# A change to a kernel

A Trainium2 kernel in raw Bass. Each change is traced through the code before it is run; then its result is given, and at the end why.

## The inputs

The reference program's inputs, by name, type and shape:

~~~text
x: float32 [4, 256, 128]
ctx_1024: float32 [4, 512, 128]
L0_xattn_ln_m_g: float32 [128]
L0_xattn_ln_m_b: float32 [128]
L0_xattn_ln_l_g: float32 [128]
L0_xattn_ln_l_b: float32 [128]
L0_xattn_Wq: float32 [128, 1024]
L0_xattn_Wkv: float32 [128, 2048]
L0_xattn_Wout: float32 [1024, 128]
L0_ffn_w_gate: float32 [8, 128]
L0_ffn_w_in: float32 [8, 512, 128]
L0_ffn_w_out: float32 [8, 128, 512]
L1_xattn_q_w: float32 [128, 128]
L1_xattn_k_w: float32 [128, 128]
L1_xattn_norm_w: float32 [128]
L1_xattn_gate_w: float32 [128, 128]
L1_xattn_gate_b: float32 [128]
L1_ffn_router_w: float32 [8, 128]
L1_ffn_router_b: float32 [8]
L1_ffn_w1: float32 [8, 512, 128]
L1_ffn_b1: float32 [8, 512]
L1_ffn_w2: float32 [8, 128, 512]
L1_ffn_b2: float32 [8, 128]
L1_ffn_ln_w: float32 [128]
L1_ffn_ln_b: float32 [128]
~~~

## The kernel

This version passes the check below. Parts that the changes do not touch are left out, as marked.

~~~python
import concourse.bass as bass
from concourse import mybir
from contextlib import ExitStack
B, SQ, SC, D = 4, 256, 512, 128
P = 128
NT = B * SQ // P
CT = SC // P
QT = SQ // P
KT = CT + QT
NK = KT * P
HEADS, DH = 16, 64
NPAIR = HEADS // 2
FIRST_PAIRS = 2
WARM_UP = 28
# ... lines 15 to 20 stand in the diff
LN2_EPS = 1e-12
HEAD_SCALE = DH ** -0.5
SCALE1 = D ** -0.5
MASKED = -1e30
def transformer_program(nc, A, out):
# ... lines 26 to 30 left out
    with ctx:
        def sb(name, shape, dt=F32):
            return ctx.enter_context(nc.sbuf_tensor(name, shape, dt))
        def sem(name):
            return ctx.enter_context(nc.semaphore(name))
# ... lines 36 to 41 left out
        x_cur = sb("x_cur", [P, NT, D])
        ctx_sb = sb("ctx_sb", [P, B, CT, D])
        ln_rows = sb("ln_rows", [P, 4, D])
        kvf = sb("kvf", [P, B, KT, D])
# ... lines 46 to 67 left out
        var_e = sb("var_e", [P, B * KT])
        rstd = sb("rstd", [P, B * KT])
        rstd2 = sb("rstd2", [P, NT])
        tmp8 = sb("tmp8", [P, NT])
        w_in_sb = sb("w_in_sb", [P, E, FT, D])
        w_out_sb = w0[:, :].rearrange("p (e f) -> p e f", e=E)
        woT = sb("woT", [P, 2, FT, D])
        moe0h = sb("moe0h", [P, E, D], F16)
        moe0l = sb("moe0l", [P, E, D], F16)
        small = sb("small", [E, 2 * D])
        wgT = sb("wgT", [P, 2, E])
        b1n = sb("b1n", [E * FT, P])
        b1T = sb("b1T", [P, E * FT])
        b1c = sb("b1c", [P, 2, FT])
        xn = sb("xn", [P, NT, D])
        xT = sb("xT", [P, NT * P])
        logits = sb("logits", [P, NT, E])
        top8 = sb("top8", [P, NT, 8])
# ... lines 86 to 92 stand in the diff
        rb_row = sb("rb_row", [P, E])
        qk1w = sb("qk1w", [P, 3, D])
        A1 = sb("A1", [P, D])
        gwT = sb("gwT", [P, D])
        kv32 = kv[:, :, :].rearrange("p a n -> p (a n)").bitcast(F32)
        ctxT = kv32[:, 0:B * SC].rearrange("p (b n) -> p b n", b=B)
# ... lines 99 to 102 left out
        w1n = sb("w1n", [P, 2, FT, D])
        w2n = sb("w2n", [P, 2, FF])
        w1Th = sb("w1Th", [P, 2, FF], F16)
        w1Tl = sb("w1Tl", [P, 2, FF], F16)
        w2Th = sb("w2Th", [P, 2, FT * D], F16)
# ... lines 108 to 114 stand in the diff
        xb = sb("xb", [P, NT, D])
        acc4 = sb("acc4", [P, NT, D])
        ps = ctx.enter_context(nc.psum_tensor("ps", [P, 8, 512], F32))
        def bank(i, lo=0, hi=512):
            return ps[:, i, lo:hi]
        S_PS = [ps[:, 0:2, :].rearrange("p a n -> p (a n)"), ps[:, 2:4, :].rearrange("p a n -> p (a n)")]
        PT_PS = ps[:, 4:6, :].rearrange("p a n -> p (a n)")
        U_BANKS = (2, 3, 6)
# ... lines 123 to 126 left out
        d_x, d_w_first, d_w_rest, d_ln = (sem(n) for n in ("d_x", "d_w_first", "d_w_rest", "d_ln"))
        d_ctx = [sem(f"d_ctx{b}") for b in range(B)]
        d_win, d_wo0, d_small, d_rows1, d_qk1w = (sem(n) for n in ("d_win", "d_wo0", "d_small", "d_rows1", "d_qk1w"))
        d_w1 = [sem("d_w1a"), sem("d_w1b")]
        d_w2 = [sem("d_w2a"), sem("d_w2b")]
        d_out = sem("d_out")
        s_const, s_v, s_xcur = sem("s_const"), sem("s_v"), sem("s_xcur")
        s_ve, s_r1, s_we, s_r2 = (sem(n) for n in ("s_ve", "s_r1", "s_we", "s_r2"))
        s_kv0, s_xhat, s_gm, s_kv, s_kvh, s_kvl = (sem(n) for n in ("s_kv0", "s_xhat", "s_gm", "s_kv", "s_kvh", "s_kvl"))
        def key_tiles(u):
            return CT + 1 + u % 2
# ... lines 138 to 142 left out
        s_wT_mm, s_wT, s_ab_mm, s_abh, s_abl = (sem(n) for n in ("s_wT_mm", "s_wT", "s_ab_mm", "s_abh", "s_abl"))
        s_kt_mm, s_kth, s_ktl = (sem(n) for n in ("s_kt_mm", "s_kth", "s_ktl"))
        s_ab, s_qk, s_qkh, s_qkl = (sem(n) for n in ("s_ab", "s_qk", "s_qkh", "s_qkl"))
        s_S, s_max, s_exp, s_T, s_pth, s_ptl = (sem(n) for n in ("s_S", "s_max", "s_exp", "s_T", "s_pth", "s_ptl"))
        s_Y, s_yh, s_yl, s_O, s_rden, s_acc = (sem(n) for n in ("s_Y", "s_yh", "s_yl", "s_O", "s_rden", "s_acc"))
# ... lines 148 to 152 left out
        e0_wT, e0_m, e0_mc = (sem(n) for n in ("e0_wT", "e0_m", "e0_mc"))
        e0_wTc = sem("e0_wTc")
        c1_mm, c1_c = sem("c1_mm"), sem("c1_c")
        n_ve, n_r, n_xn, n_T, n_Tc = (sem(n) for n in ("n_ve", "n_r", "n_xn", "n_T", "n_Tc"))
        g_mm, g_d, g_e, g_ok = (sem(n) for n in ("g_mm", "g_d", "g_e", "g_ok"))
        e0_ml, e0_xh, e0_xl = sem("e0_ml"), sem("e0_xh"), sem("e0_xl")
        f0_mm, f0_c, f0_s, f0_p, f0_x = (sem(n) for n in ("f0_mm", "f0_c", "f0_s", "f0_p", "f0_x"))
        def bank0(t, c):
            return (4 + 2 * t + c) % 8
        l1_ve, l1_r, l1_we, l1_r2, l1_hid, l1_nrm = (sem(n) for n in ("l1_ve", "l1_r", "l1_we", "l1_r2", "l1_hid", "l1_nrm"))
        l1_T, l1_Tc, l1_z, l1_zb, l1_al, l1_q, l1_qc = (sem(n) for n in ("l1_T", "l1_Tc", "l1_z", "l1_zb", "l1_al", "l1_q", "l1_qc"))
        a_S, a_max, a_exp, a_T, a_Tc, a_O, a_fin = (sem(n) for n in ("a_S", "a_max", "a_exp", "a_T", "a_Tc", "a_O", "a_fin"))
# ... lines 165 to 171 stand in the diff
        @block.sync
        def _(sp):
            wout_v = A["L0_xattn_Wout"].rearrange("(a p) d -> p a d", p=P)
            for lo, hi, s in ((0, FIRST_PAIRS, d_w_first), (FIRST_PAIRS, NPAIR, d_w_rest)):
                if lo:
                    sp.wait_ge(d_x, 16)
                load(sp, wq_sb[:, lo * P:hi * P], A["L0_xattn_Wq"][:, lo * P:hi * P], s)
                wkv_v = A["L0_xattn_Wkv"].rearrange("p (a n) -> p a n", a=2)
                load(sp, wkv_sb.rearrange("p (a n) -> p a n", a=2)[:, :, lo * P:hi * P], wkv_v[:, :, lo * P:hi * P], s)
                load(sp, wout_sb[:, lo:hi, :], wout_v[:, lo:hi, :], s)
            sp.wait_ge(d_w_rest, 48)
            for i, name in enumerate(("L0_ffn_w_gate", "L1_ffn_router_w")):
                load(sp, small[:, i * D:(i + 1) * D], A[name], d_small)
# ... lines 185 to 211 left out
        def _(pool):
# ... lines 213 to 217 left out
            def rsqrt(dst, src, s):
                pool.tensor_tensor(dst, src, minus_half[:, 0:src.shape[1]], ALU.pow).then_inc(s, 1)
# ... lines 220 to 226 left out
            def first_rsqrt(b):
                pool.wait_ge(s_ve, b + 1)
                rsqrt(rstd[:, b * KT:(b + 1) * KT], var_e[:, b * KT:(b + 1) * KT], s_r1)
            def second_rsqrt(b):
                pool.wait_ge(s_we, b + 1)
                rsqrt(rstd2[:, QT * b:QT * b + QT], tmp8[:, QT * b:QT * b + QT], s_r2)
            def affine(b):
                parts = ((0, CT), (CT, KT))
                for k, (lo, hi) in enumerate(parts):
                    pool.wait_ge(s_xhat, 2 * b + k - 1)
                    v = kvf[:, b, lo:hi, :]
                    g = ln_rows[:, 2 * k, :].unsqueeze(1).broadcast_to([P, hi - lo, D])
                    pool.tensor_tensor(v, v, g, ALU.mult).then_inc(s_gm, 1)
                for k, (lo, hi) in enumerate(parts):
                    pool.wait_ge(s_gm, 2 * b + k - 1)
                    v = kvf[:, b, lo:hi, :]
                    h = ln_rows[:, 2 * k + 1, :].unsqueeze(1).broadcast_to([P, hi - lo, D])
                    pool.tensor_tensor(v, v, h, ALU.add).then_inc(s_kv, 1)
# ... lines 245 to 256 left out
            for b in range(B):
                pool.wait_ge(s_kvh, b + 1)
                pool.tensor_tensor(kvl[:, b, :, :], kvf[:, b, :, :], kvh[:, b, :, :], ALU.subtract).then_inc(s_kvl, 1)
# ... lines 260 to 267 left out
            for h in range(2, HEADS):
                head_weights(h)
            def rsqrt_half(c, src_sem, count, dst_sem, dst=rstd, src=var_e):
                pool.wait_ge(src_sem, count)
# ... lines 272 to 283 stand in the diff
            for t in range(4):
                add_scaled(t)
            rsqrt_half(0, l1_ve, 1, l1_r)
            add_scaled(4)
            add_scaled(5)
            rsqrt_half(0, l1_we, 1, l1_r2, rstd2, tmp8)
            add_scaled(6)
            add_scaled(7)
            rsqrt_half(1, l1_ve, 2, l1_r)
            rsqrt_half(1, l1_we, 2, l1_r2, rstd2, tmp8)
            for c in range(2):
                rsqrt_half(c, n_ve, 3 + c, n_r)
# ... lines 296 to 303 stand in the diff
            for b in range(B):
                load(act, ctx_sb[:, b, :, :], ctx_v[:, b, :, :], d_ctx[b])
                if b == 0:
                    for i, name in enumerate(("ln_m_g", "ln_m_b", "ln_l_g", "ln_l_b")):
                        load(act, ln_rows[:, i, :], A["L0_xattn_" + name].partition_broadcast(P), d_ln)
            def weights_T(p):
# ... lines 310 to 312 left out
                nc.scalar.copy(wqkvT[:, p % 2, :, :], bank(p % 2, 0, 384).rearrange("p (a n) -> p a n", a=3)).then_inc(s_wT, 1)
            def kv_high(b):
                wait_keys(act, b, 2)
                nc.scalar.copy(kvh[:, b, :, :], kvf[:, b, :, :]).then_inc(s_kvh, 1)
            def keys_T_high(b, k):
                act.wait_ge(s_kt_mm, 2 * b + k + 1)
                lo, hi = KEY_PARTS[k]
                nc.scalar.copy(kth[:, b, lo:hi], bank(7 - k, 0, hi - lo)).then_inc(s_kth, 1)
            weights_T(0)
            for p in range(NPAIR):
# ... lines 323 to 325 left out
                nc.scalar.copy(ab_all[:, 2 * p:2 * p + 2, 0::2, :], AB_PS[p % 2]).then_inc(s_abh, 1)
# ... lines 327 to 330 left out
            def probs_T_high(n, k, j):
                act.wait_ge(s_T, n * 2 + (j + 1))
                nc.scalar.copy(pth[:, k % 2, :, j * P:(j + 1) * P],
                               PT_PS[:, 0:NK].rearrange("p (i q) -> p i q", i=KT)).then_inc(s_pth, 1)
            def exponentials(n, k, j, first):
                act.wait_ge(s_max, n * 2 + (j + 1))
                if not first:
# ... lines 338 to 340 left out
            def queries_high(n, k):
                act.wait_ge(s_qk, n + 1)
                nc.scalar.activation(qkh[:, k % 2, :], QK_PS, ACT.Copy, scale=HEAD_SCALE).then_inc(s_qkh, 1)
            def attended_high(n, k):
                act.wait_ge(s_Y, n + 1)
                nc.scalar.copy(yh[:, k % 2, :], Y_PS).then_inc(s_yh, 1)
# ... lines 347 to 364 left out
            def w_out_T(e):
# ... lines 366 to 368 left out
                nc.scalar.copy(woT[:, e % 2, :, :], bank(e % 2).rearrange("p (t n) -> p t n", t=FT)).then_inc(e0_wTc, 1)
# ... lines 370 to 373 left out
            w_out_T(2)
            attended_high(ITEMS - 1, 7)
            for e in range(3, E):
                w_out_T(e)
# ... lines 378 to 387 stand in the diff
            nc.scalar.copy(A1[:, :], bank(6, 256, 384)).then_inc(c1_c, 1)
            def norm_T(i, c, src):
                act.wait_ge(n_T, i + 1)
                nc.scalar.copy(xT[:, 512 * c:512 * c + 512], src).then_inc(n_Tc, 1)
            def gate_tanh(k):
                act.wait_ge(g_d, k + 1)
                nc.scalar.activation(g12[:, 2, :], g12[:, 0, :], ACT.Tanh, scale=0.5).then_inc(g_e, 1)
            for c in range(2):
                norm_T(c, c, bank(c))
                act.wait_ge(n_Tc, c + 1)
# ... lines 398 to 410 stand in the diff
                act.wait_ge(l1_T, 2 * c + 2)
                nc.scalar.copy(normT[:, 512 * c:512 * c + 512], bank(7)).then_inc(l1_Tc, 1)
                act.wait_ge(l1_q, c + 1)
                nc.scalar.activation(q1T[:, 512 * c:512 * c + 512], bank(5), ACT.Copy, scale=SCALE1).then_inc(l1_qc, 1)
                act.wait_ge(l1_zb, c + 1)
                v = alpha[:, 4 * c:4 * c + 4, :]
                nc.scalar.activation(v, v, ACT.Tanh, scale=0.5).then_inc(l1_al, 1)
# ... lines 418 to 424 left out
            def probs_T1(u):
# ... lines 426 to 429 left out
                nc.scalar.copy(pt1[:, u % 2, 0:k, :], PT_PS[:, 0:k * P].rearrange("p (i q) -> p i q", i=k)).then_inc(a_Tc, 1)
            def x_high(c):
                act.wait_ge(n_Tc, 3 + c)
                nc.scalar.copy(xTh[:, 512 * c:512 * c + 512], xT[:, 512 * c:512 * c + 512]).then_inc(f1_xh, 1)
            def high_weights(e, s, w):
                act.wait_ge(f1_wT, e * 2 + (w + 1))
                nc.scalar.copy((w1Th, w2Th)[w][:, s, :], bank(w)).then_inc(f1_wh, 1)
            def biases(e, s):
                nc.scalar.copy(b1c[:, s, :], b1T[:, at(e * FT, FT)]).then_inc(f1_b1, 1)
            exp1(0)
            for u in range(NT - 1):
                exp1(u + 1)
                probs_T1(u)
            norm_T(2, 0, bank(1))
            x_high(0)
# ... lines 445 to 457 stand in the diff
                act.wait_ge(f1_b1, e + 1)
                hidden(e, s, 0, g, i == 0)
                if i == 0 and s == 0:
                    norm_T(3, 1, bank(7))
                    x_high(1)
                if i == 0 and s == 1:
                    act.wait_ge(f1_gT, 1)
                    nc.scalar.copy(gT[:, :], ps[0:NT * E, 7, 0:P]).then_inc(f1_gTc, 1)
# ... lines 466 to 477 left out
        def _(dve):
# ... lines 479 to 489 left out
            def variances(lo, hi, eps, s):
                settle()
                for i in range(lo, hi):
                    step(nc.vector.bn_aggr(mv[:, i, :], stats[:, i, :]))
                settle()
                nc.vector.tensor_scalar(var_e[:, lo:hi], mv[:, lo:hi, 1], eps, None, ALU.add).then_inc(s, 1)
            def key_stats(b):
                for j in range(QT):
                    stats_of(x_cur[:, QT * b + j, :], b * KT + CT + j)
                dve.wait_ge(d_ctx[b], 16)
                for i in range(CT):
                    stats_of(ctx_sb[:, b, i, :], b * KT + i)
                variances(b * KT, (b + 1) * KT, LN_EPS, s_ve)
            def latents_second_norm(b):
                k, t = b * KT + CT, tmp8[:, QT * b:QT * b + QT]
                dve.wait_ge(s_r1, b + 1)
                link(nc.vector.tensor_tensor(t, mv[:, k:k + QT, 1], rstd[:, k:k + QT], ALU.mult))
                link(nc.vector.tensor_tensor(t, t, rstd[:, k:k + QT], ALU.mult))
                nc.vector.tensor_scalar(t, t, LN_EPS, None, ALU.add).then_inc(s_we, 1)
            def latents_rstd(b):
                k = b * KT + CT
                dve.wait_ge(s_r2, b + 1)
                link(nc.vector.tensor_tensor(rstd[:, k:k + QT], rstd[:, k:k + QT], rstd2[:, QT * b:QT * b + QT], ALU.mult))
            def key_source(b, i):
                return ctx_sb[:, b, i, :] if i < CT else x_cur[:, QT * b + i - CT, :]
            def centre_first_keys():
                dve.wait_ge(d_ln, 64)
                for i in range(KT):
                    step(nc.vector.scalar_tensor_tensor(kvf[:, 0, i, :], key_source(0, i), mv[:, i, 0:1],
                                                        ln_rows[:, 2 * (i // CT), :], ALU.subtract, ALU.mult))
            def normalise_first_keys():
                def tile(i):
                    return nc.vector.scalar_tensor_tensor(kvf[:, 0, i, :], kvf[:, 0, i, :], rstd[:, i:i + 1],
                                                          ln_rows[:, 2 * (i // CT) + 1, :], ALU.mult, ALU.add)
                settle()
                for i in range(CT - 1):
                    tile(i)
                tile(CT - 1).then_inc(s_kv0, 1)
                latents_rstd(0)
                tile(CT)
                tile(CT + 1).then_inc(s_kv0, 1)
            def normalise_keys(b):
                def tile(i):
                    k = b * KT + i
                    return nc.vector.tensor_scalar(kvf[:, b, i, :], key_source(b, i), mv[:, k, 0:1], rstd[:, k:k + 1],
                                                   ALU.subtract, ALU.mult)
                for i in range(CT - 1):
                    tile(i)
                tile(CT - 1).then_inc(s_xhat, 1)
                latents_rstd(b)
                tile(CT)
                tile(CT + 1).then_inc(s_xhat, 1)
            def head_weights_low(p):
                dve.wait_ge(s_abh, p + 1)
                nc.vector.tensor_tensor(ab_all[:, 2 * p:2 * p + 2, 1::2, :], AB_PS[p % 2],
                                        ab_all[:, 2 * p:2 * p + 2, 0::2, :], ALU.subtract).then_inc(s_abl, 1)
# ... lines 546 to 548 left out
            def keys_part_low(b, k):
                dve.wait_ge(s_kth, 2 * b + k + 1)
                lo, hi = KEY_PARTS[k]
                nc.vector.tensor_tensor(ktl[:, b, lo:hi], bank(7 - k, 0, hi - lo), kth[:, b, lo:hi],
                                        ALU.subtract).then_inc(s_ktl, 1)
# ... lines 554 to 579 left out
            def maximum(n, j, first):
                dve.wait_ge(s_S, n * 2 + (j + 1))
                if not first:
# ... lines 583 to 585 left out
            def probs_T_low(n, k, j):
                dve.wait_ge(s_pth, n * 2 + (j + 1))
                q = slice(j * P, j * P + P)
                nc.vector.tensor_tensor(ptl[:, k % 2, :, q], PT_PS[:, 0:NK].rearrange("p (i q) -> p i q", i=KT),
                                        pth[:, k % 2, :, q], ALU.subtract).then_inc(s_ptl, 1)
            def attended_low(n, k):
                dve.wait_ge(s_yh, n + 1)
                nc.vector.tensor_tensor(yl[:, k % 2, :], Y_PS, yh[:, k % 2, :], ALU.subtract).then_inc(s_yl, 1)
            def queries_low(n, k):
                dve.wait_ge(s_qkh, n + 1)
                nc.vector.scalar_tensor_tensor(qkl[:, k % 2, :], QK_PS, HEAD_SCALE, qkh[:, k % 2, :],
                                               ALU.mult, ALU.subtract).then_inc(s_qkl, 1)
            def accumulate(n, k, first):
                b, d = k % B, slice(2 * (k % 8), 2 * (k % 8) + 2)
# ... lines 600 to 603 left out
                for j in range(QT):
                    if not first:
                        dve.wait_ge(s_acc, n * 2 + (j - 2 * B + 1))
                    t = x_cur[:, QT * b + j, :]
                    nc.vector.scalar_tensor_tensor(t, O_PS[:, j * P:(j + 1) * P], rden[:, 2 * (k % 8) + j, :], t,
                                                   ALU.mult, ALU.add).then_inc(s_acc, 1)
            def item(n, k, start=3, first=False, last=False):
# ... lines 611 to 619 left out
                if start >= 2:
                    accumulate(n - 2, (k - 2) % 8, first and k - 2 < B)
            queries_low(0, 0)
            for k in range(8):
                item(k, k, start=min(k, 3), first=True)
# ... lines 625 to 629 left out
            def half_variances(c, eps, s):
                variances(4 * c, 4 * c + 4, eps, s)
            def tile_pair_stats(n):
                dve.wait_ge(s_acc, 2 * n + 2)
                for j in range(QT):
                    stats_of(x_cur[:, QT * (n % B) + j, :], QT * (n % B) + j)
# ... lines 636 to 639 left out
            half_variances(0, LN_EPS, n_ve)
# ... lines 641 to 645 left out
            half_variances(1, LN_EPS, n_ve)
            def normalise(c, src, s):
                for t in range(4 * c, 4 * c + 4):
                    nc.vector.tensor_scalar(xn[:, t, :], src[:, t, :], mv[:, t, 0:1], rstd[:, t:t + 1],
                                            ALU.subtract, ALU.mult).then_inc(s, 1)
            for c in range(2):
                dve.wait_ge(n_r, c + 1)
                normalise(c, x_cur, n_xn)
            def route(k, lg):
                dve.wait_ge(g_mm, k + 1)
                if k:
                    dve.wait_ge(d_rows1, 80)
                    link(nc.vector.tensor_tensor(logits[:, :, :], lg, rb_row[:, :].unsqueeze(1).broadcast_to([P, NT, E]), ALU.add))
# ... lines 659 to 663 left out
                nc.vector.tensor_tensor(g12[:, 0, :], top8[:, :, 0], top8[:, :, 1], ALU.subtract).then_inc(g_d, 1)
# ... lines 665 to 667 left out
                step(nc.vector.tensor_scalar(g12[:, 0, :], g12[:, 2, :], 0.5, 0.5, ALU.mult, ALU.add))
                step(nc.vector.tensor_scalar(g12[:, 1, :], g12[:, 2, :], -0.5, 0.5, ALU.mult, ALU.add))
# ... lines 670 to 675 left out
                for r in range(2):
                    step(nc.vector.tensor_tensor(hit[:, r, :, :], hit[:, r, :, :],
                                                 g12[:, r, :].unsqueeze(2).broadcast_to([P, NT, E]), ALU.mult))
                settle()
                nc.vector.tensor_tensor(gates[:, :, :], hit[:, 0, :, :], hit[:, 1, :, :], ALU.add).then_inc(g_ok, 1)
                dve.wait_ge(g_ok, k + 1)
            for c in range(2):
                dve.wait_ge(e0_mc, c + 1)
                nc.vector.tensor_tensor(moe0l[:, 4 * c:4 * c + 4, :], bank(2 + c).rearrange("p (e n) -> p e n", e=4),
                                        moe0h[:, 4 * c:4 * c + 4, :], ALU.subtract).then_inc(e0_ml, 1)
            for c in range(2):
                v = slice(512 * c, 512 * c + 512)
                dve.wait_ge(e0_xh, c + 1)
                nc.vector.tensor_tensor(xTl[:, v], xT[:, v], xTh[:, v], ALU.subtract).then_inc(e0_xl, 1)
# ... lines 690 to 703 stand in the diff
            def summed_stats(t):
                dve.wait_ge(f0_x, t + 1)
                stats_of(x_cur[:, t, :], t)
            def rms(c):
                h, r = tmp8[:, 4 * c:4 * c + 4], rstd[:, 4 * c:4 * c + 4]
                dve.wait_ge(l1_r, c + 1)
                link(nc.vector.tensor_tensor(h, mv[:, 4 * c:4 * c + 4, 1], r, ALU.mult))
                link(nc.vector.tensor_tensor(h, h, r, ALU.mult))
                nc.vector.tensor_scalar(h, h, RMS_EPS, None, ALU.add).then_inc(l1_we, 1)
            def normed_half(c):
                normalise(c, x_cur, l1_hid)
                dve.wait_ge(l1_r2, c + 1)
                dve.wait_ge(l1_hid, 4 * c + 4)
                for t in range(4 * c, 4 * c + 4):
                    nc.vector.scalar_tensor_tensor(normed[:, t, :], xn[:, t, :], rstd2[:, t:t + 1], rows1[:, 0, :],
                                                   ALU.mult, ALU.mult).then_inc(l1_nrm, 1)
            def gate_bias(c):
                dve.wait_ge(l1_z, c + 1)
                nc.vector.tensor_tensor(alpha[:, 4 * c:4 * c + 4, :], bank(4).rearrange("p (t n) -> p t n", t=4),
                                        rows1[:, 1, :].unsqueeze(1).broadcast_to([P, 4, D]), ALU.add).then_inc(l1_zb, 1)
                v = x_cur[:, 4 * c:4 * c + 4, :]
                step(nc.vector.tensor_tensor(v, v, xn[:, 4 * c:4 * c + 4, :], ALU.add))
            def alpha_half(c):
                dve.wait_ge(l1_al, c + 1)
                v = alpha[:, 4 * c:4 * c + 4, :]
                step(nc.vector.tensor_scalar(v, v, 0.5, 0.5, ALU.mult, ALU.add))
# ... lines 730 to 736 left out
            half_variances(0, LN_EPS, l1_ve)
# ... lines 738 to 745 left out
            half_variances(1, LN_EPS, l1_ve)
# ... lines 747 to 750 left out
            def max1(u):
# ... lines 752 to 756 left out
                link(nc.vector.tensor_tensor(diagonal, diagonal, causal[:, :], ALU.add))
                nc.vector.tensor_reduce(neg_max[:, u % 2:u % 2 + 1], S_PS[u % 2][:, 0:n], op=ALU.max, axis=AX.X,
                                        negate=True).then_inc(a_max, 1)
            def finish1(u):
# ... lines 761 to 763 left out
                link(nc.vector.scalar_tensor_tensor(acc4[:, u, :], bank(6 + u % 2, 0, D), rden[:, u, :], xn[:, u, :],
                                                    ALU.mult, ALU.subtract))
                link(nc.vector.tensor_tensor(acc4[:, u, :], acc4[:, u, :], alpha[:, u, :], ALU.mult))
                nc.vector.tensor_tensor(x_cur[:, u, :], x_cur[:, u, :], acc4[:, u, :], ALU.add).then_inc(a_fin, 1)
                dve.wait_ge(a_fin, u + 1)
                stats_of(x_cur[:, u, :], u)
            def x_low(c):
                dve.wait_ge(f1_xh, c + 1)
                nc.vector.tensor_tensor(xTl[:, 512 * c:512 * c + 512], xT[:, 512 * c:512 * c + 512],
                                        xTh[:, 512 * c:512 * c + 512], ALU.subtract).then_inc(f1_xl, 1)
            def low_weights(e, s, w):
                hi, lo = ((w1Th, w1Tl), (w2Th, w2Tl))[w]
                dve.wait_ge(f1_wh, e * 2 + (w + 1))
                nc.vector.tensor_tensor(lo[:, s, :], bank(w), hi[:, s, :], ALU.subtract).then_inc(f1_wl, 1)
# ... lines 778 to 781 left out
            settle()
            for u in range(NT):
                if u + 2 < NT:
                    max1(u + 2)
# ... lines 786 to 791 stand in the diff
                if u == 4:
# ... lines 793 to 808 stand in the diff
                    if not first:
                        dve.wait_ge(f1_acc, e * 8 + (t - 7))
                    nc.vector.scalar_tensor_tensor(
                        acc4[:, t, :], bank(4 + q // 2, (q % 2) * D, (q % 2 + 1) * D), gates[:, t, at(e, 1)],
                        xn[:, t, :] if first else acc4[:, t, :], ALU.mult, ALU.add).then_inc(f1_acc, 1)
            def add_b2(c):
# ... lines 815 to 820 left out
                nc.vector.tensor_tensor(v, v, bank(7).rearrange("p (t n) -> p t n", t=4), ALU.add).then_inc(f1_b2c, 1)
                dve.wait_ge(f1_b2c, c + 1)
            def expert(e, s, i, last=False):
                static = i == 0
                low_hidden(e, 0, static)
                if static and s == 0:
                    x_low(1)
                else:
                    add_expert(e - 1, 1, static)
                if static and s == 1:
                    add_b2(0)
                    add_b2(1)
                if not last:
                    low_weights(e + 1, 1 - s, 0)
                    low_weights(e + 1, 1 - s, 1)
                low_hidden(e, 1, static)
                if static and s == 0:
# ... lines 838 to 844 stand in the diff
                expert(e, e, 0)
            for i in range(1, E // 2):
                for s in range(2):
                    expert(2 * i + s, s, i, last=2 * i + s == E - 1)
# ... lines 849 to 860 stand in the diff
            for t in range(4):
# ... lines 862 to 873 stand in the diff
            def transpose(dst, src):
                return nc.tensor.transpose(dst, src, ident[:, :])
            pe.wait_ge(s_const, 3)
            for i in range(WARM_UP):
# ... lines 878 to 888 left out
            def weights_AB(p):
# ... lines 890 to 892 left out
                for h in range(2):
                    r = slice(DH * h, DH * h + DH)
# ... lines 895 to 898 left out
            def keys_T(b):
                for k, (lo, hi) in enumerate(KEY_PARTS):
# ... lines 901 to 903 left out
                    for i in range(lo // P, hi // P):
                        last = transpose(bank(7 - k, i * P - lo, i * P - lo + P), kvf[:, b, i, :])
# ... lines 906 to 913 left out
            def queries(n, k, heads):
# ... lines 915 to 917 left out
                lat = slice(SC, NK)
# ... lines 919 to 921 left out
            def scores(n, k, j, first):
# ... lines 923 to 926 left out
                if not first:
                    pe.wait_ge(s_exp, n * 2 + (j - 1))
                q = slice(j * P, j * P + P)
                for w, keys, start in ((qkh, kth, True), (qkh, ktl, False), (qkl, kth, False)):
                    for lo, hi in ((0, 512), (512, NK)):
                        last = mm(S_PS[j][:, lo:hi], w[:, k % 2, q], keys[:, b, lo:hi], start=start,
                                  stop=w is qkl, skip_group_check=True)
                last.then_inc(s_S, 1)
            def probs_T(n, j, first):
                pe.wait_ge(s_exp, n * 2 + (j + 1))
                if not first:
# ... lines 938 to 955 left out
            def project(n, k, start):
# ... lines 957 to 960 left out
                for j in range(QT):
                    o, q = O_PS[:, j * P:(j + 1) * P], slice(j * P, j * P + P)
# ... lines 963 to 994 left out
            def w_out_T(e):
                if e >= 2:
                    pe.wait_ge(e0_wTc, e - 1)
                for f in range(FT):
                    last = transpose(bank(e % 2, f * P, (f + 1) * P), w_out_sb[:, e, f * P:(f + 1) * P])
                last.then_inc(e0_wT, 1)
            def w_in_out(e):
# ... lines 1002 to 1004 left out
                for f in range(FT):
                    last = mm(bank(2 + e // 4, (e % 4) * D, (e % 4 + 1) * D), w_in_sb[:, e, f, :], woT[:, e % 2, f, :],
                              start=f == 0, stop=f == FT - 1)
# ... lines 1008 to 1016 left out
            project(ITEMS - 2, 6, B)
            w_in_out(2)
            attend(ITEMS - 1, 7, 1, B)
            w_in_out(3)
# ... lines 1021 to 1032 stand in the diff
            nc.tensor.transpose(bank(6, E, 2 * E), small[:, D:2 * D], ident[0:E, 0:E])
            nc.tensor.transpose(bank(6, 16, 16 + E * FT), b1n[:, :], ident[0:E * FT, 0:E * FT])
            transpose(bank(6, 128, 256), qk1w[:, 2, :])
            mm(bank(6, 256, 384), qk1w[:, 0, :], qk1w[:, 1, :], start=True, stop=True).then_inc(c1_mm, 1)
            def norm_T(need, c, dst):
# ... lines 1038 to 1041 left out
            def router(k, dst):
                for t in range(NT):
                    if t % 4 == 0:
                        pe.wait_ge(n_Tc, 2 * k + t // 4 + 1)
                    last = mm(dst[:, t * E:(t + 1) * E], xT[:, t * P:(t + 1) * P], wgT[:, k, :], start=True, stop=True)
                last.then_inc(g_mm, 1)
# ... lines 1048 to 1066 stand in the diff
                    mm(dst, xTh[:, tok], low, start=False, stop=False)
                    mm(dst, xTl[:, tok], high, start=False, stop=True).then_inc(f0_mm, 1)
            def norms_T1(c):
# ... lines 1070 to 1077 stand in the diff
                        last = transpose(bank(6 + w, q * P, (q + 1) * P), src[:, 4 * c + q, :])
                    last.then_inc(l1_T, 1)
            def gate_and_queries(c):
                pe.wait_ge(l1_Tc, 2 * c + 1)
# ... lines 1082 to 1089 stand in the diff
                last.then_inc(l1_z, 1)
                pe.wait_ge(l1_Tc, 2 * c + 2)
                if c:
                    pe.wait_ge(l1_qc, 1)
                mm(bank(5), A1[:, :], normT[:, 512 * c:512 * c + 512], start=True, stop=True).then_inc(l1_q, 1)
            def scores1(u):
                b, sp = u // 2, S_PS[u % 2]
# ... lines 1097 to 1104 stand in the diff
                mm(sp[:, SC:SC + n], q1T[:, u * P:(u + 1) * P], normT[:, b * SQ:b * SQ + n], start=True, stop=True).then_inc(a_S, 1)
            def probs_T1(u):
                pe.wait_ge(a_exp, u + 1)
                if u == 0:
# ... lines 1109 to 1115 left out
            def attend1(u):
# ... lines 1117 to 1120 left out
                for i in range(key_tiles(u)):
                    v = ctx_sb[:, b, i, :] if i < CT else normed[:, QT * b + i - CT, :]
                    last = mm(bank(6 + u % 2, 0, D), pt1[:, u % 2, i, :], v, start=i == 0, stop=i == key_tiles(u) - 1)
                last.then_inc(a_O, 1)
# ... lines 1125 to 1130 stand in the diff
            norms_T1(1)
            gate_and_queries(1)
            pe.wait_ge(l1_Tc, 4)
            scores1(1)
            def expert_T(e, s, i, w, first):
                pe.wait_ge((d_w1, d_w2)[w][s], i * 16 + 16)
                if not first:
                    pe.wait_ge(f1_wl, e * 2 + (w - 1))
                for f in range(FT):
                    src = w2n[:, s, f * P:(f + 1) * P] if w else w1n[:, s, f, :]
                    last = transpose(bank(w, f * P, (f + 1) * P), src)
                last.then_inc(f1_wT, 1)
            for u in range(NT):
                if u == NT - 1:
                    pe.wait_ge(a_exp, NT - 1)
                    norm_T(12, 0, bank(1))
                    expert_T(0, 0, 0, 0, True)
# ... lines 1148 to 1156 stand in the diff
                tok = slice(512 * c, 512 * c + 512)
                for f in range(FT):
                    if not static or 4 * (2 * e + c) + f >= 3:
                        pe.wait_ge(f1_gelu, e * 8 + (4 * c + f - 2))
                    u, fs = bank(U_BANKS[(g * FT + f) % 3]), slice(f * P, f * P + P)
# ... lines 1162 to 1164 left out
            def down(e, s, c, static):
                if c == 0:
                    pe.wait_ge(f1_wl, e * 2 + 2)
                pe.wait_ge(f1_hl, e * 8 + (4 * c + 4))
                for q in range(4):
                    if q % 2 == 0 and not (static and e == 0 and c == 0):
                        pe.wait_ge(f1_acc, e * 8 + (4 * c + q - 2))
                    o, tok = bank(4 + q // 2, (q % 2) * D, (q % 2 + 1) * D), slice(q * P, q * P + P)
                    for f in range(FT):
                        w = slice(f * D, f * D + D)
                        mm(o, hh[:, c, f, tok], w2Th[:, s, w], start=f == 0, stop=False)
                        mm(o, hh[:, c, f, tok], w2Tl[:, s, w], start=False, stop=False)
                        last = mm(o, hl[:, c, f, tok], w2Th[:, s, w], start=False, stop=f == FT - 1)
                    if q % 2:
                        last.then_inc(f1_V, 1)
# ... lines 1180 to 1184 left out
            def expert(e, s, i, g, last=False):
                up(e, s, 0, g, i == 0)
                if i == 0:
                    pe.wait_ge(g_ok, 2)
                    pe.wait_ge(d_b2, 16 * NT)
                    transpose(ps[0:NT * E, 7, 0:P], gates[:, :, :].rearrange("p t e -> p (t e)")).then_inc(f1_gT, 1)
# ... lines 1191 to 1194 left out
                if not last:
                    for w in range(2):
                        expert_T(e + 1, 1 - s, i + s, w, False)
                up(e, s, 1, g + 1, i == 0)
                down(e, s, 0, i == 0)
            def expert_0():
                up(0, 0, 0, 0, True)
                norm_T(16, 1, bank(7))
                for w in range(2):
                    expert_T(1, 1, 0, w, False)
# ... lines 1205 to 1207 left out
                pe.wait_ge(n_Tc, 4)
# ... lines 1209 to 1221 left out
def kernel(**inputs):
# ... lines 1223 to 1232 left out
    out = nc.dram_tensor("out_0", (B, SQ, D), _mybir.dt.float32, kind="ExternalOutput").ap()
# ... lines 1234 to 1236 left out
~~~

## The check

Each version is built for the chip and then run in the instruction-level simulator with its race detector on. The run must end, and the outputs must be finite and agree with the reference within bounds. A version can fail by a data race, a semaphore race, a deadlock, NaN or inf, wrong values, a read of memory that it has not written, or a refusal by the build. The simulator fills memory that was never written with NaN and refuses most reads of bytes that still belong to an earlier tile.

## Change 1, to the kernel above

~~~diff
--- before.py
+++ after.py
@@ -15,6 +15,7 @@
 KEY_PARTS = ((0, SC), (SC, NK))
 ITEMS = HEADS * B
 E, TOPK, FF = 8, 2, 512
+E_VECTOR = 5
 FT = FF // P
 LN_EPS = 1e-5
 RMS_EPS = 1e-6
@@ -86,7 +87,7 @@
         idx8 = sb("idx8", [P, NT, 8], U32)
         idxf = sb("idxf", [P, NT, 8])
         g12 = sb("g12", [P, 3, NT])
-        scaled = sb("scaled", [P, 2, E // 2, D])
+        scaled = sb("scaled", [P, 2, E - E_VECTOR, D])
         hit = sb("hit", [P, 2, NT, E])
         gates = sb("gates", [P, NT, E])
         rows1 = sb("rows1", [P, 4, D])
@@ -108,7 +109,8 @@
         w2Tl = sb("w2Tl", [P, 2, FT * D], F16)
         xTh = sb("xTh", [P, NT * P], F16)
         xTl = sb("xTl", [P, NT * P], F16)
-        hf = sb("hf", [P, 2, 512])
+        hf = sb("hf", [P, FT, 512])
+        gelu_first = sb("gelu_first", [P, FT])
         hh, hl = (ab_all[:, 8 * i:8 * i + 8, :, :].rearrange("p (c f) a n -> p c f (a n)", c=2) for i in range(2))
         gT = sb("gT", [NT * E, P])
         b2d = sb("b2d", [NT * E, NT, D])
@@ -165,7 +167,7 @@
         f1_wT, f1_wh, f1_wl, f1_U, f1_gelu, f1_hh, f1_hl, f1_V, f1_acc = (
             sem(n) for n in ("f1_wT", "f1_wh", "f1_wl", "f1_U", "f1_gelu", "f1_hh", "f1_hl", "f1_V", "f1_acc"))
         f1_gT, f1_gTc, f1_b2, f1_b2c, f1_xh, f1_xl = (sem(n) for n in ("f1_gT", "f1_gTc", "f1_b2", "f1_b2c", "f1_xh", "f1_xl"))
-        f1_b1 = sem("f1_b1")
+        f1_b1, f1_g0 = sem("f1_b1"), sem("f1_g0")
         d_b2, s_b2z, z_xb, z_s = sem("d_b2"), sem("s_b2z"), sem("z_xb"), sem("z_s")
         z_fin = sem("z_fin")
         block = ctx.enter_context(nc.Block())
@@ -272,12 +274,13 @@
                 rsqrt(dst[:, 4 * c:4 * c + 4], src[:, 4 * c:4 * c + 4], dst_sem)
             def add_scaled(t):
                 v = scaled[:, t % 2, :, :]
-                pool.wait_ge(f0_s, 4 * t + 4)
-                pool.tensor_tensor(v[:, 0:2, :], v[:, 0:2, :], v[:, 2:4, :], ALU.add).then_inc(f0_p, 1)
-                pool.wait_ge(f0_p, 2 * t + 1)
-                pool.tensor_tensor(v[:, 0, :], v[:, 0, :], v[:, 1, :], ALU.add).then_inc(f0_p, 1)
+                for i in range(2):
+                    pool.wait_ge(f0_s, 3 * t + 2 + i)
+                    if i:
+                        pool.wait_ge(f0_p, 2 * t + 1)
+                    pool.tensor_tensor(v[:, 0, :], v[:, 0, :], v[:, 1 + i, :], ALU.add).then_inc(f0_p, 1)
                 pool.wait_ge(f0_p, 2 * t + 2)
-                pool.wait_ge(f0_c, 8 * (t // 2) + 8)
+                pool.wait_ge(f0_c, 2 * E_VECTOR * (t // 2 + 1))
                 pool.tensor_tensor(x_cur[:, t, :], x_cur[:, t, :], v[:, 0, :], ALU.add).then_inc(f0_x, 1)
             for c in range(2):
                 rsqrt_half(c, n_ve, c + 1, n_r)
@@ -296,8 +299,11 @@
             pool.wait_ge(a_fin, NT)
             pool.tensor_tensor(xb[:, :, :], x_cur[:, :, :], rows1[:, 3, :].unsqueeze(1).broadcast_to([P, NT, D]),
                                ALU.add).then_inc(z_xb, 1)
-            for c in range(2):
-                rsqrt_half(c, n_ve, 5 + c, n_r)
+            rsqrt_half(0, n_ve, 5, n_r)
+            for q in range(2):
+                pool.wait_ge(n_ve, 6 + q)
+                v = slice(4 + 2 * q, 6 + 2 * q)
+                rsqrt(rstd[:, v], var_e[:, v], n_r)
         @block.scalar
         def _(act):
             load(act, x_cur[:, :, :], A["x"].rearrange("b (j p) d -> p (b j) d", p=P), d_x)
@@ -378,10 +384,7 @@
             for c in range(2):
                 act.wait_ge(e0_m, 4 * c + 4)
                 nc.scalar.copy(moe0h[:, 4 * c:4 * c + 4, :], bank(2 + c).rearrange("p (e n) -> p e n", e=4)).then_inc(e0_mc, 1)
-            for b in range(B):
-                act.wait_ge(c1_mm, b + 1)
-                nc.scalar.copy(ctxT[:, b, :], bank(4 + b % 2)).then_inc(c1_c, 1)
-            act.wait_ge(c1_mm, B + 1)
+            act.wait_ge(c1_mm, 1)
             nc.scalar.copy(wgT[:, :, :], bank(6, 0, 2 * E).rearrange("p (a n) -> p a n", a=2)).then_inc(c1_c, 1)
             nc.scalar.copy(b1T[:, :], bank(6, 16, 16 + E * FT)).then_inc(c1_c, 1)
             nc.scalar.copy(gwT[:, :], bank(6, 128, 256)).then_inc(c1_c, 1)
@@ -398,13 +401,24 @@
                 nc.scalar.copy(xTh[:, 512 * c:512 * c + 512], xT[:, 512 * c:512 * c + 512]).then_inc(e0_xh, 1)
             gate_tanh(0)
             act.wait_ge(g_ok, 1)
-            for t in range(NT):
+            def scale_experts(t):
                 act.wait_ge(f0_mm, 2 * t + 2)
                 if t >= 2:
                     act.wait_ge(f0_x, t - 1)
-                for e in range(4):
-                    nc.scalar.activation(scaled[:, t % 2, e, :], bank(bank0(t, 1), e * D, (e + 1) * D), ACT.Copy,
-                                         scale=gates[:, t, 4 + e:5 + e]).then_inc(f0_s, 1)
+                for e in range(E_VECTOR, E):
+                    nc.scalar.activation(scaled[:, t % 2, e - E_VECTOR, :], bank(bank0(t, 1), (e - 4) * D, (e - 3) * D), ACT.Copy,
+                                         scale=gates[:, t, e:e + 1]).then_inc(f0_s, 1)
+            def context_T(b):
+                act.wait_ge(c1_mm, b + 2)
+                nc.scalar.copy(ctxT[:, b, :], bank(4 + b % 2)).then_inc(c1_c, 1)
+            for t in range(6):
+                scale_experts(t)
+            context_T(0)
+            context_T(1)
+            scale_experts(6)
+            context_T(2)
+            scale_experts(7)
+            context_T(3)
             for c in range(2):
                 act.wait_ge(l1_T, 2 * c + 1)
                 nc.scalar.copy(xT[:, 512 * c:512 * c + 512], bank(6)).then_inc(l1_Tc, 1)
@@ -445,13 +459,14 @@
             high_weights(0, 0, 0)
             probs_T1(NT - 1)
             high_weights(0, 0, 1)
+            nc.scalar.activation(gelu_first[:, :], b1T[:, 0:FT], ACT.Gelu).then_inc(f1_g0, 1)
             def hidden(e, s, c, g, static):
                 for f in range(FT):
                     m = e * 8 + (4 * c + f)
                     act.wait_ge(f1_U, m + 1)
-                    if not static or m >= 2:
-                        act.wait_ge(f1_hl, m - 1)
-                    nc.scalar.activation(hf[:, f % 2, :], bank(U_BANKS[(g * FT + f) % 3]), ACT.Gelu,
+                    if not static or m >= FT:
+                        act.wait_ge(f1_hl, m - (FT - 1))
+                    nc.scalar.activation(hf[:, f, :], bank(U_BANKS[(g * FT + f) % 3]), ACT.Gelu,
                                          bias=b1c[:, s, f:f + 1]).then_inc(f1_gelu, 1)
             def expert(e, s, i, g, last=False):
                 biases(e, s)
@@ -690,14 +705,16 @@
             dve.wait_ge(s_const, 6)
             route(0, bank(6, 0, NT * E).rearrange("p (t e) -> p t e", t=NT))
             def add_pair(k):
-                done = 8 * k
-                for e in range(4):
+                done = 2 * E_VECTOR * k
+                for e in range(E_VECTOR):
                     for t in (2 * k, 2 * k + 1):
                         if e == 0:
                             dve.wait_ge(f0_mm, 2 * t + 1)
                         else:
                             dve.wait_ge(f0_c, done - 1)
-                        nc.vector.scalar_tensor_tensor(x_cur[:, t, :], bank(bank0(t, 0), e * D, (e + 1) * D),
+                        if e == 4:
+                            dve.wait_ge(f0_mm, 2 * t + 2)
+                        nc.vector.scalar_tensor_tensor(x_cur[:, t, :], bank(bank0(t, e // 4), e % 4 * D, (e % 4 + 1) * D),
                                                        gates[:, t, e:e + 1], x_cur[:, t, :],
                                                        ALU.mult, ALU.add).then_inc(f0_c, 1)
                         done += 1
@@ -786,6 +803,7 @@
                 if u == NT - 1:
                     x_low(0)
                     low_weights(0, 0, 0)
+                    low_weights(0, 0, 1)
                 finish1(u)
                 if u == 3:
                     half_variances(0, LN_EPS, n_ve)
@@ -793,16 +811,17 @@
                     dve.wait_ge(n_r, 3)
                     normalise(0, x_cur, n_xn)
             def low_hidden(e, c, static):
-                for f in range(FT):
-                    m = e * 8 + (4 * c + f)
-                    dve.wait_ge(f1_gelu, m + 1)
-                    if not (static and e == 0):
-                        dve.wait_ge(f1_V, e * 4 + (2 * c - 2))
-                    nc.vector.tensor_copy(hh[:, c, f, :], hf[:, f % 2, :]).then_inc(f1_hh, 1)
-                    dve.wait_ge(f1_hh, m + 1)
-                    nc.vector.tensor_tensor(hl[:, c, f, :], hf[:, f % 2, :], hh[:, c, f, :], ALU.subtract).then_inc(f1_hl, 1)
-            def add_expert(e, c, first):
-                for q in range(4):
+                if not (static and e == 0):
+                    dve.wait_ge(f1_V, e * 4 + (2 * c - 2))
+                for pair in range(0, FT, 2):
+                    for f in (pair, pair + 1):
+                        dve.wait_ge(f1_gelu, e * 8 + (4 * c + f + 1))
+                        nc.vector.tensor_copy(hh[:, c, f, :], hf[:, f, :]).then_inc(f1_hh, 1)
+                    for f in (pair, pair + 1):
+                        dve.wait_ge(f1_hh, e * 8 + (4 * c + f + 1))
+                        nc.vector.tensor_tensor(hl[:, c, f, :], hf[:, f, :], hh[:, c, f, :], ALU.subtract).then_inc(f1_hl, 1)
+            def add_expert(e, c, first, tiles=range(4)):
+                for q in tiles:
                     t = 4 * c + q
                     if q % 2 == 0:
                         dve.wait_ge(f1_V, e * 4 + (2 * c + q // 2 + 1))
@@ -838,7 +857,6 @@
                     route(1, bank(7, 0, NT * E).rearrange("p (t e) -> p t e", t=NT))
                 add_expert(e, 0, static and s == 0)
             half_variances(1, LN_EPS, n_ve)
-            low_weights(0, 0, 1)
             dve.wait_ge(n_r, 4)
             normalise(1, x_cur, n_xn)
             for e in range(2):
@@ -849,12 +867,12 @@
             def last_stats(t):
                 dve.wait_ge(f1_acc, (E - 1) * NT + t + 1)
                 stats_of(acc4[:, t, :], t)
-            def last_norm(c):
-                dve.wait_ge(n_r, 5 + c)
-                for t in range(4 * c, 4 * c + 4):
+            def last_norm(lo, hi, count):
+                dve.wait_ge(n_r, count)
+                for t in range(lo, hi):
                     nc.vector.scalar_tensor_tensor(acc4[:, t, :], acc4[:, t, :], mv[:, t, 0:1], rows1[:, 2, :],
                                                    ALU.subtract, ALU.mult).then_inc(z_s, 1)
-                for t in range(4 * c, 4 * c + 4):
+                for t in range(lo, hi):
                     dve.wait_ge(z_s, t + 1)
                     nc.vector.scalar_tensor_tensor(acc4[:, t, :], acc4[:, t, :], rstd[:, t:t + 1], xb[:, t, :],
                                                    ALU.mult, ALU.add).then_inc(z_fin, 1)
@@ -862,12 +880,14 @@
                 last_stats(t)
             half_variances(0, LN2_EPS, n_ve)
             dve.wait_ge(z_xb, 1)
-            last_norm(0)
-            add_expert(E - 1, 1, False)
-            for t in range(4, NT):
-                last_stats(t)
-            half_variances(1, LN2_EPS, n_ve)
-            last_norm(1)
+            last_norm(0, 4, 5)
+            for q in (0, 2):
+                add_expert(E - 1, 1, False, (q, q + 1))
+                last_stats(4 + q)
+                last_stats(5 + q)
+                variances(4 + q, 6 + q, LN2_EPS, n_ve)
+            last_norm(4, 6, 6)
+            last_norm(6, 8, 7)
         @block.tensor
         def _(pe):
             mm = nc.tensor.matmul
@@ -1021,12 +1041,6 @@
             project(ITEMS - 1, 7, B)
             for e in range(4, E):
                 w_in_out(e)
-            for b in range(B):
-                if b >= 2:
-                    pe.wait_ge(c1_c, b - 1)
-                for i in range(CT):
-                    last = transpose(bank(4 + b % 2, i * P, (i + 1) * P), ctx_sb[:, b, i, :])
-                last.then_inc(c1_mm, 1)
             pe.wait_ge(d_small, 48)
             pe.wait_ge(d_qk1w, 48)
             nc.tensor.transpose(bank(6, 0, E), small[:, 0:D], ident[0:E, 0:E])
@@ -1048,19 +1062,20 @@
             pe.wait_ge(e0_wTc, E)
             norm_T(4, 0, bank(0))
             norm_T(8, 1, bank(1))
-            pe.wait_ge(c1_c, B + 4)
+            pe.wait_ge(c1_c, 4)
             router(0, bank(6))
             pe.wait_ge(g_d, 1)
             pe.wait_ge(e0_ml, 2)
             pe.wait_ge(e0_xl, 2)
             pe.wait_ge(s_acc, 2 * ITEMS)
+            def banks0_free(t):
+                pe.wait_ge(f0_c, 2 * E_VECTOR * (t // 2 + 1))
+                pe.wait_ge(f0_s, 3 * (t + 1))
             def experts0(t):
                 tok = slice(t * P, (t + 1) * P)
                 for c in range(2):
                     if t >= 4 and c == 0:
-                        pe.wait_ge(f0_c, 8 * ((t - 4) // 2 + 1))
-                    if t >= 4 and c == 1:
-                        pe.wait_ge(f0_s, 4 * (t - 3))
+                        banks0_free(t - 4)
                     high, low = (m[:, 4 * c:4 * c + 4, :].rearrange("p e n -> p (e n)") for m in (moe0h, moe0l))
                     dst = bank(bank0(t, c))
                     mm(dst, xTh[:, tok], high, start=True, stop=False)
@@ -1070,8 +1085,7 @@
                 if c:
                     pe.wait_ge(l1_Tc, 2)
                 else:
-                    pe.wait_ge(f0_c, 24)
-                    pe.wait_ge(f0_s, 24)
+                    banks0_free(5)
                 for w, (src, s) in enumerate(((xn, l1_hid), (normed, l1_nrm))):
                     pe.wait_ge(s, 4 * c + 4)
                     for q in range(4):
@@ -1082,8 +1096,7 @@
                 if c:
                     pe.wait_ge(l1_zb, 1)
                 else:
-                    pe.wait_ge(f0_c, 24)
-                    pe.wait_ge(f0_s, 20)
+                    pe.wait_ge(c1_c, B + 4)
                 for q in range(4):
                     t = 4 * c + q
                     last = mm(bank(4, q * D, (q + 1) * D), xT[:, t * P:(t + 1) * P], gwT[:, :], start=True, stop=True)
@@ -1097,8 +1110,7 @@
                 if u >= 2:
                     pe.wait_ge(a_exp, u - 1)
                 else:
-                    pe.wait_ge(f0_c, 32)
-                    pe.wait_ge(f0_s, 28 + 4 * u)
+                    banks0_free(6 + u)
                 pe.wait_ge(l1_qc, u // 4 + 1)
                 mm(sp[:, 0:SC], q1T[:, u * P:(u + 1) * P], ctxT[:, b, :], start=True, stop=True)
                 n = key_tiles(u) * P - SC
@@ -1125,6 +1137,13 @@
             for t in range(NT - 1):
                 experts0(t)
             experts0(NT - 1)
+            banks0_free(4)
+            for b in range(B):
+                if b >= 2:
+                    pe.wait_ge(c1_c, b + 3)
+                for i in range(CT):
+                    last = transpose(bank(4 + b % 2, i * P, (i + 1) * P), ctx_sb[:, b, i, :])
+                last.then_inc(c1_mm, 1)
             norms_T1(0)
             gate_and_queries(0)
             scores1(0)
@@ -1148,9 +1167,10 @@
                 probs_T1(u)
                 if u + 2 < NT:
                     scores1(u + 2)
+                if u == NT - 1:
+                    pe.wait_ge(n_Tc, 3)
+                    expert_T(0, 0, 0, 1, True)
                 attend1(u)
-            pe.wait_ge(n_Tc, 3)
-            expert_T(0, 0, 0, 1, True)
             def up(e, s, c, g, static):
                 if c == 0:
                     pe.wait_ge(f1_wl, e * 2 + 1)
~~~

### Trace

1. The hunks, in diff order.
 - `E_VECTOR = 5`; `scaled` shrinks from 4 to 3 slots.
 - `hf` goes from 2 to 4 slots; `gelu_first` [128, 4] and `f1_g0` are added.
 - Pool `add_scaled`: waits on `f0_s`, `f0_p`, `f0_c`. The tail `rsqrt` is split in three on `n_ve`/`n_r`.
 - ACT: context copies move after the expert scaling, `c1_mm`/`c1_c` are renumbered, `scale_experts` covers experts 5..7, a Gelu is added, and the `hidden` wait changes.
 - DVE: `add_pair` covers experts 0..4; `low_weights(0, 0, 1)` moves; `low_hidden` works in pairs; `add_expert` takes tiles; the last norm is split.
 - PE: context transposes move after `experts0`, `banks0_free` is added, and `expert_T(0, 0, 0, 1, True)` moves before `attend1(7)`.

2. `scaled`. ACT writes slots e-5 = 0, 1, 2, with three `f0_s` increments per t. Pool for t=0 waits 2 and adds slot 1, then waits 3 and `f0_p` 1 and adds slot 2. For t=4 it waits 14, 15 and `f0_p` 9; for t=7, 23, 24 and 15. Two `f0_p` increments per tile match 2t+2. May ACT refill slot t%2 too early? `act.wait_ge(f0_x, t - 1)` requires tile t-2 to have been added. Closed.

3. `add_pair`. `done = 10 * k`; for k=0 the first waiting op is e=1, t=0 with done=2, waiting `f0_c` 1, the earlier write of that tile. Last: k=3, e=4, t=7 has done=39 and waits 38, which covers op 38, tile 7's e=3 update. Ten increments per pair give 10, 20, 30, 40, matching Pool's `2 * E_VECTOR * (t // 2 + 1)`. Expert 4 sits at columns 0:128 of `bank0(t, 1)`, since `moe0h[:, 4:8]` starts there, and its matmul is covered by `f0_mm` 2t+2. ACT reads (e-4)*128 = 128, 256, 384. The values are right.

4. Is the bank shared? DVE's e=4 read and ACT's three reads both touch `bank0(t, 1)`, for instance bank 5 at t=0. Both wait for `f0_mm` 2t+2; neither waits for the other. They are reads of disjoint columns, so no byte is changed by either. The Trainium skill's PSUM page says that on silicon ScalarE and VectorE reads of one bank and quadrant at the same time also raise a collision. Overlap is plausible: ACT at t=3 is held by `f0_x` 2, which follows pair 0, so it can run near DVE's e=4 of pair 1. As a byte race there is no writer. Whether the check counts two reads as a bank conflict is not shown. This stays open as a possible B.

5. PE reuse of these banks. Banks are (4+2t+c)%8: t=4 uses 4, 5; t=5 uses 6, 7; t=6 uses 0, 1; t=7 uses 2, 3. `experts0(4)` calls `banks0_free(0)`: `f0_c` 10, `f0_s` 3, so both readers of both banks are done. `experts0(7)` waits 20 and 12. `norms_T1(0)` writes 6, 7 after `banks0_free(5)`: 30, 18. `scores1(0)` and `(1)` write banks 0-1 and 2-3 after 40, 21 and 40, 24. All cover DVE's new read as well as ACT's reads.

6. Context transposes. `c1_mm` reaches 1 with the setup matmul; ACT's four copies give `c1_c` 4, and `router(0)` waits 4, so `wgT` is written and bank 6 is drained. After `banks0_free(4)` (30, 15) banks 4, 5 are free. b=0, 1 raise `c1_mm` to 2, 3; `context_T` waits b+2 and raises `c1_c` to 5..8. b=2 waits 5 and b=3 waits 6, the copies from the same bank. `gate_and_queries(0)` waits 8 before writing bank 4, and bank 5 follows in program order. `scores1` reads `ctxT` after that.

7. Deadlock there? ACT order is scale 0..5, context 0, 1, scale 6, context 2, scale 7, context 3. Context 0 needs `f0_c` 30, which needs `f0_mm` 12, already issued by PE. Scale 6 needs `f0_x` 5, hence Pool's `rsqrt_half(0, l1_ve, 1, l1_r)` before `add_scaled(4)`; its variances need tiles 0..3 only. Scale 7 needs `f0_x` 6, which needs `f0_c` 30 and `f0_s` 18. None needs PE beyond `experts0`. The DVE order around lines 730 to 745 is left out; the old `norms_T1(0)` already required `f0_c` 24, three full pairs, and the new 30 is the same three pairs. No cycle appears.

8. Did the removed `c1_c` waits guard the setup writes into bank 6? They showed ACT's context copies done, which wait on PE only, and PE's `project` precedes them anyway. `ctx_sb` stays whole until `attend1`, which reads it later. Lines 123 to 126 are left out, so older bank names cannot be checked further.

9. `hf`. For m=4 ACT waits `f1_hl` 1, the reader of slot 0's former content m=0; for m=63 it waits 60, m=59 in slot 3. DVE in `low_hidden` waits `f1_V` e*4+2c-2 once: e=1, c=0 gives 2, the two increments of `down(0, c=0)`. Then gelu f+1, copy, and `f1_hh` before each subtraction. `f1_hl` still increments in f order 0..3, and ACT runs up to four ahead without needing a later DVE step. Closed.

10. `gelu_first` reads `b1T[:, 0:4]`, written by ACT before `c1_c` 2. ACT has since waited on its own later increment `n_Tc`, and the page on PSUM calls that queue strict FIFO, so the copy is complete. Nothing reads the output or waits on `f1_g0`. SBUF grows by 4096 - 1024 + 16 = 3088 bytes per partition; the total cannot be formed.

11. `expert_T(0, 0, 0, 1, True)` writes bank 1. Its prior reader is ACT's `norm_T(2, 0, bank(1))`, covered by `n_Tc` 3. ACT then runs `probs_T1(7)` and `high_weights(0, 0, 1)`. PE issued `probs_T1(7)` before, so neither blocks the other. DVE at u=7 waits `f1_wh` 2 before `finish1(7)`; ACT's path to it needs PE's `probs_T1(7)` and the transpose, both before `attend1(7)`, and not `finish1(7)`. Closed. For `up(0)` on bank 6, `f1_wl` 1 still follows `finish1(6)` on DVE.

12. Tail. `n_ve` reaches 5, 6, 7 and `n_r` follows. `add_expert(7, 1)` for q=0 waits `f1_V` 31, for q=2 waits 32. `last_stats(4)` waits `f1_acc` 61 and `last_stats(7)` waits 64, both reached by the tiles just added. Pool reads `var_e[4:6]` while DVE may write `var_e[6:8]`: disjoint. `last_norm(4, 6, 6)` waits `z_s` 5, 6; the last call waits 7, 8. Counts agree.

13. Weighing. No count, index or order of writes is found wrong. The riskiest new access is DVE's e=4 read in `bank0(t, 1)`: `dve.wait_ge(f0_mm, 2 * t + 2)` closes it against the matmul, and `banks0_free` against the next writer. Its pairing with ACT's reads is unordered and remains the main way to fail, as a bank conflict. Since no writer takes part, a pass is the likelier result.

Verdict before the run: it passes the check (chance of passing: 66 in 100).

### Result

The version failed with a data race.

~~~text
PsumBankConflict: PSUM bank conflict (core 0): DVE READ(ps) and the earlier Activation READ(ps) both use PSUM bank 5, partitions 0-31, and nothing orders them: the earlier instruction is Activation instruction #443 and engine DVE is only synchronized with Activation instructions through #440.
Prior Instruction I-871 : ACT Activation out=[dt.float32@scaled_set+256:[[768, 128], [1, 128]]] in=[dt.float32@ps_set+2944:[[4096, 128], [1, 128]], 0, dt.float32@gates_set+7:[[64, 128], [1, 1]], 0] func=ActivationFunctionType.Copy  update:S[f0_s]++1
Current Instruction I-2141 : DVE TensorScalarPtr wait:S[f0_mm]>=2 out=[dt.float32@x_cur_set:[[1024, 128], [1, 128]]] in=[dt.float32@ps_set+2560:[[4096, 128], [1, 128]], dt.float32@gates_set+4:[[64, 128], [1, 1]], dt.float32@x_cur_set:[[1024, 128], [1, 128]]] op0=AluOpType.mult reverse0=False op1=AluOpType.add reverse1=False apply_transpose=False is_tensor_scalar_addr=False is_scalar_tensor_tensor=True is_tensor_tensor_scan=False negate_second_output=False  update:S[f0_c]++1
~~~

## Trying a fix

Step 4 found it: bank 5 is `bank0(0, 1)`; Activation #443, scale `gates` +7, is expert 7, and the DVE read with `f0_mm` 2, `gates` +4, is expert 4. The repair must order each such pair; ACT waiting on `f0_c` adds no wait inside `add_pair`.

~~~diff
--- before.py
+++ after.py
@@ -404,4 +404,5 @@
             def scale_experts(t):
                 act.wait_ge(f0_mm, 2 * t + 2)
+                act.wait_ge(f0_c, 2 * E_VECTOR * (t // 2 + 1) - 1 + t % 2)
                 if t >= 2:
                     act.wait_ge(f0_x, t - 1)
~~~

Expert 4 of tiles 0 to 7 raises `f0_c` to 9, 10, 19, 20, 29, 30, 39, 40, exactly the new waits, so ACT reads each shared bank after DVE. `banks0_free` still covers both readers before PE writes again. A deadlock would need DVE to wait for later ACT or PE work before its last pair; the left-out order likely does not. Faults hidden behind this early stop, perhaps around the moved context transposes, are the larger risk. Chance of passing: 84 in 100.

The patched version passed the check.

The run confirms that the added `f0_c` wait removes the conflict and causes no deadlock; the patched version was not run on a chip. The patch cures the fault. It gives up the overlap of ACT's scaling of a tile with DVE's work on experts 0 to 4 of that tile. "The repair must order each such pair" is too strong: leaving all reads of `bank0(t, 1)` to one engine would do. The forecast's "likely does not" guessed at left-out DVE lines.

## Why change 1 failed

The deciding rule is in the message and in the Trainium skill's PSUM page: two engines' accesses to one bank and quadrant that nothing orders conflict, reads against reads included, disjoint columns included. Before the change DVE read only `bank0(t, 0)` and ACT only `bank0(t, 1)`, so the two shared no bank within a tile.

A chip would be exposed too: the skill reports `PSUM_COLLISION`, and mostly wrong data, for a ScalarE read and a VectorE read that overlap in time on one bank and quadrant.

The trace in hindsight. Step 4 found the pair and cited the rule. It then set the rule aside with "As a byte race there is no writer" and "Whether the check counts two reads as a bank conflict is not shown". Step 13 turned that into a pass "Since no writer takes part". The assumption was that a conflict needs a write, yet the page cited in step 4 names reads against reads.

The printed waits sufficed to decide: `act.wait_ge(f0_mm, 2 * t + 2)` and `dve.wait_ge(f0_mm, 2 * t + 2)` both fire on one event, and nothing in either loop orders the two reads.

Step 13 is right that `dve.wait_ge(f0_mm, 2 * t + 2)` closes the access against the matmul and that its pairing with ACT's reads is unordered; its weighing is wrong. Step 7's "None needs PE beyond `experts0`" is not exact: each `context_T` waits for PE's context transposes, which follow `experts0(NT - 1)`, though no cycle comes of it. The counts in steps 2, 3 and 5 stand, and the patched version passes with them unchanged.

To carry over. When work on a PSUM bank is split anew between engines, check that every two accesses by different engines (TensorE, ScalarE, VectorE) to the same bank and quadrant are ordered, directly or through other waits, reads of disjoint columns included.
